# A change to a kernel

A Trainium2 kernel in raw Bass. Each change is traced through the code before it is run; then its result is given, and at the end why.

## The inputs

From the reference program:

~~~python
kernel_name = 'mk_adaln_attn_ffn_d1_seqx_r8_1b65b6'
~~~

The reference program's inputs, by name, type and shape:

~~~text
x: float32 [4, 256, 128]
cond_1024: float32 [4, 128]
L0_cond_w_q: float32 [128, 128]
L0_cond_b_q: float32 [128]
L0_cond_w_k: float32 [128, 128]
L0_cond_b_k: float32 [128]
L0_cond_w_v: float32 [128, 128]
L0_cond_b_v: float32 [128]
L0_cond_w_o: float32 [128, 128]
L0_cond_b_o: float32 [128]
L0_cond_w_f1: float32 [128, 512]
L0_cond_b_f1: float32 [512]
L0_cond_w_f2: float32 [512, 128]
L0_cond_b_f2: float32 [128]
L0_cond_w_ada: float32 [128, 768]
L0_cond_b_ada: float32 [768]
L0_attn_W_dq: float32 [128, 32]
L0_attn_W_uq: float32 [32, 128]
L0_attn_W_dkv: float32 [128, 32]
L0_attn_W_uk: float32 [32, 128]
L0_attn_W_uv: float32 [32, 128]
L0_attn_W_o: float32 [128, 128]
L0_cond2_Wx: float32 [128, 512]
L0_cond2_Wh: float32 [128, 512]
L0_cond2_b: float32 [512]
L0_ffn_w1: float32 [128, 512]
L0_ffn_b1: float32 [512]
L0_ffn_w2: float32 [512, 128]
L0_ffn_b2: float32 [128]
~~~

## The kernel

This version passes the check below. Parts that the changes do not touch are left out, as marked.

~~~python
import math
from contextlib import ExitStack
import concourse.bass as bass
from concourse import mybir
ALU = mybir.AluOpType
ACT = mybir.ActivationFunctionType
AX = mybir.AxisListType
F32 = mybir.dt.float32
F16 = mybir.dt.float16
BF16 = mybir.dt.bfloat16
B, S, D, H = 4, 256, 128, 16
HD = D // H
FF = 512
P = 128
HALVES = S // P
TILES = B * HALVES
GROUP = 4
NG = H // GROUP
FC = FF // P
VP = 32
LN_EXP = "natural_log_exp_and_others"
TANH_EXP = "exp_and_others"
EPS = 1e-7
MAX_TANH_ARG = 1.0 - 1e-5
CLIP = math.atanh(0.9999899864196777)
LN_EPS = 1e-6
TINY = EPS * EPS
SERIES_TO = 0.25
def _beta(a, b):
    return math.exp(math.lgamma(a) + math.lgamma(b) - math.lgamma(a + b))
HEADS_UP = _beta(HD / 2, 0.5) / _beta(D / 2, 0.5)
SCALE = 1.0 / math.sqrt(HD)
MASKED = -1e30
QK_SCALE = 1024.0
SLOTS = 4
(X_SQ, ARG, IS_SMALL, LN_MINUS, LN_PLUS, N_SQ, ALPHA, V_FACTOR, NORM_SQ, U_NORM,
 XY, TANH_N, Y_FACTOR, Y_SQ, X_WEIGHT, U_WEIGHT, DENOM, F1_FACTOR, ROOT, NEWTON, GUARDED) = range(21)
SMALL_COLS = 21
STEPS = 32
CHUNKS = S // STEPS
GW = 4 * B
H_SCALE = 4096.0
W_SCALE = 16.0
A_SCALE = H_SCALE * W_SCALE
BF16_PARTS = 3
BIAS_ROWS = BF16_PARTS * 4
def adaln_attention_lstm_ffn(nc, x, cond, w_q, b_q, w_k, b_k, w_v, b_v, w_o, b_o, w_f1, b_f1, w_f2, b_f2,
                             w_ada, b_ada, W_dq, W_uq, W_dkv, W_uk, W_uv, W_o, Wx, Wh, b_g, w1, b1, w2, b2, out):
    with ExitStack() as ctx:
        def sb(name, shape, dt=F32):
            return ctx.enter_context(nc.sbuf_tensor(name, shape, dt))
        def ps(name, shape, dt=F32):
            return ctx.enter_context(nc.psum_tensor(name, shape, dt))
        def sem(name):
            return ctx.enter_context(nc.semaphore(name))
        ident = sb("ident", [P, P])
# ... lines 57 to 78 left out
        wx = sb("wx", [P, 4, D])
        wh = sb("wh", [P, 4, D])
        bg = sb("bg", [1, 4, D])
        bg_rows = sb("bg_rows", [BIAS_ROWS, D], BF16)
        gate_cols = sb("gate_cols", [BIAS_ROWS, STEPS * GW], BF16)
        wox = sb("wox", [P, 4, D])
        wha = sb("wha", [P, 4, D], F16)
        whb = sb("whb", [P, 4, D], F16)
# ... lines 87 to 112 left out
        oTs = sb("oTs", [P, 2, S])
# ... lines 114 to 116 left out
        st6 = sb("st6", [P, TILES, 6])
        mv = sb("mv", [P, TILES, 2])
        nq = sb("nq", [P, 3, 3 * TILES])
        hn_x = tb[:].rearrange("p t n -> p (t n)")[:, 0:3 * TILES * H]
        hn_t = tb[:].rearrange("p t n -> p (t n)")[:, 512:512 + 3 * TILES * H]
        mx = sb("mx", [P, 2, GROUP])
        pt_mla = q_sq[:].rearrange("p a t h d -> p (a t h d)")[:, 1024:2048].rearrange("p (a n) -> p a n", a=2)
        q_tm_flat = q_tm[:].rearrange("p a t h d -> p (a t h d)")
        wdT = q_tm_flat[0:64, 0:P]
        woT = q_tm_flat[:, 0:P]
        bg_parts = p_mla[0:1].rearrange("p a n -> p (a n)").bitcast(BF16)[:, 0:BIAS_ROWS * D].rearrange("p (r n) -> p r n", n=D)
        gates = sb("gates", [P, 2, 5 * B])
        so = sb("so", [P, 2, B])
        pr = sb("pr", [P, 2, 2 * B])
        th = sb("th", [P, 2, B])
        ha = sb("ha", [P, 2, B], F16)
        hb = sb("hb", [P, 2, B], F16)
        h0 = sb("h0", [P, B])
        hist = v_tm[:].rearrange("p t n -> p (t n)").rearrange("p (t b) -> p t b", b=B)
        gel = ta[:].rearrange("p (a f) n -> p a f n", a=2)
        o_sb = tb[:, 0:2, :]
        xT = x1_tm[:].rearrange("p t n -> p (t n)")
        oT = qT[:].rearrange("p t n -> p (t n)")
        bank = ps("bank", [P, 8, 512])
        ld_x = sem("ld_x")
        ld_ada = sem("ld_ada")
        ld_qkv = sem("ld_qkv")
        ld_cff = sem("ld_cff")
        ld_mla = sem("ld_mla")
# ... lines 146 to 218 left out
        mo_turned = sem("mo_turned")
        mo_normed = sem("mo_normed")
# ... lines 221 to 223 left out
        bias_ready = sem("bias_ready")
        wo_turned = sem("wo_turned")
        woT_ready = sem("woT_ready")
        wox_mm = sem("wox_mm")
        wox_ready = sem("wox_ready")
        x_turned = sem("x_turned")
        xT_ready = sem("xT_ready")
        w_ready = sem("w_ready")
        h_ready = sem("h_ready")
        hb_ready = sem("hb_ready")
        hist_ready = sem("hist_ready")
        gates_mm = sem("gates_mm")
        gates_act = sem("gates_act")
        c_new = sem("c_new")
        th_act = sem("th_act")
        p_ready = sem("p_ready")
        ff_mm = sem("ff_mm")
        gel_ready = sem("gel_ready")
        y_mm = sem("y_mm")
        y_ready = sem("y_ready")
        stored = [sem("stored_even"), sem("stored_odd")]
        block = ctx.enter_context(nc.Block())
        qk_f = q_tm[:].rearrange("p a t h d -> p (a t h) d")
        def doubled(a):
            return a.unsqueeze(2).to_broadcast([P, TILES * H, 2, HD])
        x_tiles = x.rearrange("b (h p) d -> p (b h) d", p=P)
        x_steps = x.rearrange("b (c t) d -> b t c d", t=STEPS)
        out_steps = out.rearrange("b (c t) d -> c t b d", t=STEPS)
        def row(a):
            return a.rearrange("(a n) -> a n", a=1)
        def spread(a, n=P):
            return row(a).partition_broadcast(n).rearrange("p a n -> p (a n)")
        def column(a, c):
            return a.rearrange("(c p) -> p c", c=c)
        def flat(a):
            return a.rearrange("p t n -> p (t n)")
        UNITS = [(0, g, b, 0) for g in range(NG) for b in range(B)]
        UNITS += [(1, g, b, i) for g in range(NG) for b in range(B) for i in range(2)]
        GROUPS = [(half, g, b) for half in range(HALVES) for g in range(NG) for b in range(B)]
        FIRST_UNITS = B * NG
        SECOND_UNITS = 2 * B * NG
        ADA_PARTS = ((0, 2 * D), (2 * D, 6 * D))
        INPUTS_AT = {STEPS - 4: (0, 3), STEPS - 3: (3, 6), STEPS - 2: (6, 9)}
        free_steps = [t for t in range(S) if t % STEPS not in INPUTS_AT]
        slot_of = {t: divmod(i, 3) for i, t in enumerate(free_steps)}
        NO_SLOT = (S, 0)
        TAIL_FROM = free_steps[3 * (SECOND_UNITS + 3) + 2]
        FFN_FROM = S // 2
        FFN_EVERY = 16
        PIECES = [(c, 0, P) for c in range(CHUNKS - 1)] + [(CHUNKS - 1, 0, P - VP), (CHUNKS - 1, P - VP, P)]
        LAST = len(PIECES) - 1
        FFN_STEPS = [FFN_FROM + FFN_EVERY * c for c in range(CHUNKS - 1)] + [S - VP // B]
        ffn_of = {t0 + i: (p, i) for p, t0 in enumerate(FFN_STEPS) for i in range(min(FFN_EVERY, S - t0))}
        NO_PIECE = (LAST, S)
        def group_of(m):
            return m if m < FIRST_UNITS else FIRST_UNITS + (m - FIRST_UNITS) // 2
        def last_unit(g):
            return g if g < FIRST_UNITS else FIRST_UNITS + 2 * (g - FIRST_UNITS) + 1
        def blocks(m):
            half, g, b, i = UNITS[m]
            if half == 0:
                return [(GROUP * g + j, j, 0) for j in range(GROUP)]
            return [(GROUP * g + 2 * i + j, 2 * i + j, kc) for j in range(2) for kc in range(2)]
# ... lines 287 to 289 left out
        def _(sp):
# ... lines 291 to 316 left out
            for w_s, w_d in ((wx, Wx), (wh, Wh)):
                src = w_d.rearrange("k (g n) -> k g n", g=4)
                sp.dma_start(w_s[:, 0, :], src[:, 2, :]).then_inc(ld_rnn, 16)
                sp.dma_start(w_s[:, 1:3, :], src[:, 0:2, :]).then_inc(ld_rnn, 16)
                sp.dma_start(w_s[:, 3, :], src[:, 3, :]).then_inc(ld_rnn, 16)
            bsrc = row(b_g).rearrange("a (g n) -> a g n", g=4)
            sp.dma_start(bg[:, 0, :], bsrc[:, 2, :]).then_inc(ld_rnn, 16)
            sp.dma_start(bg[:, 1:3, :], bsrc[:, 0:2, :]).then_inc(ld_rnn, 16)
            sp.dma_start(bg[:, 3, :], bsrc[:, 3, :]).then_inc(ld_rnn, 16)
            sp.dma_start(w1s[:], w1).then_inc(ld_rnn, 16)
            sp.dma_start(b1s[:], column(b1, FC), allow_slow_non_contiguous=True).then_inc(ld_rnn, 16)
            sp.dma_start(w2s[:], w2.rearrange("(c p) d -> p c d", p=P)).then_inc(ld_rnn, 16)
            sp.dma_start(b2s[:], row(b2)).then_inc(ld_rnn, 16)
# ... lines 330 to 332 left out
            for g in range(NG):
                sp.wait_ge(qT_ready, g + 1)
                for j in range(GROUP):
                    rows = slice(SLOTS * HD * j, SLOTS * HD * (j + 1))
                    sp.dma_start(q_slab[rows, GROUP * g + j, :], qS[rows, g, :]).then_inc(slab_group[g], 16)
            sp.wait_ge(bias_part, 2 * BF16_PARTS - 1)
            sp.dma_start(bg_rows[:], bg_parts).then_inc(bias_ready, 16)
            sp.wait_ge(zeros, 3)
            sp.wait_ge(mq_ready, 2)
            for h in range(H):
                sp.dma_start(qz[h * HD:(h + 1) * HD, h, :], flat(qT[h * HD:(h + 1) * HD])).then_inc(qz_group[h // GROUP], 16)
            for p, (c, a, z) in enumerate(PIECES):
                sp.wait_ge(y_ready, p + 1)
# ... lines 346 to 349 left out
        def _(pool):
            nc.gpsimd.memset(ident[:], 0.0).then_inc(consts, 1)
            nc.gpsimd.memset(mask[:], 0.0).then_inc(consts, 1)
            nc.gpsimd.memset(gate_cols[:], 0.0).then_inc(consts, 1)
            nc.gpsimd.memset(ones[:], 1.0).then_inc(consts, 1)
            pool.wait_ge(consts, 4)
            nc.gpsimd.affine_select(out=ident[:], in_=ident[:], compare_op=ALU.not_equal, fill=1.0, base=0,
                                    pattern=[[-1, P]], channel_multiplier=1).then_inc(consts, 1)
            nc.gpsimd.affine_select(out=mask[:], in_=mask[:], compare_op=ALU.is_ge, fill=MASKED, base=0,
                                    pattern=[[0, GROUP], [-1, P]], channel_multiplier=1).then_inc(consts, 1)
            pool.wait_ge(consts, 5)
            nc.gpsimd.tensor_copy(identb[:], ident[:]).then_inc(consts, 1)
            nc.gpsimd.tensor_copy(identh[:], ident[:]).then_inc(consts, 1)
            nc.gpsimd.memset(vaug[:], 0.0).then_inc(vaug_zero, 1)
            pool.wait_ge(vaug_zero, 1)
            nc.gpsimd.memset(vaug[:, :, :, HD:HD + 1], HEADS_UP).then_inc(zeros, 1)
            nc.gpsimd.memset(q_slab, 0.0).then_inc(zeros, 1)
            for i in range(BF16_PARTS):
                nc.gpsimd.affine_select(out=gate_cols[:], in_=gate_cols[:], compare_op=ALU.not_equal, fill=1.0, base=-4 * i,
                                        pattern=[[0, STEPS], [-1, 4], [0, B]], channel_multiplier=1).then_inc(consts, 1)
                pool.wait_ge(consts, 9 + i)
            pool.wait_ge(score_mm, 2 * B * NG)
# ... lines 372 to 386 left out
        def _(act):
            act.dma_start(x_tm[:], x_tiles).then_inc(ld_x, 16)
            taken = [0, 0, 0]
            def col(k):
                return small[:, k, :]
            def root(a, y):
                taken[0] += 1
                act.wait_ge(roots_in, taken[0])
                nc.scalar.activation(y, a, ACT.Ln).then_inc(act_ch, 1)
                taken[1] += 1
                act.wait_ge(act_ch, taken[1])
                nc.scalar.activation(y, y, ACT.Exp, scale=-0.5).then_inc(roots_out, 1)
            def squared(src):
                for k in range(2):
                    taken[2] += 1
                    act.wait_ge(sq_in, taken[2])
                    ts = slice(TILES // 2 * k, TILES // 2 * (k + 1))
                    nc.scalar.activation(flat(tb[:, ts]), flat(src[:, ts]), ACT.Square).then_inc(sq_out, 1)
            def front_roots(k):
                root(col(ARG), col(ROOT))
                act.wait_ge(ratio_ready, k)
                nc.scalar.activation(col(LN_PLUS), col(ARG), ACT.Ln, bias=1.0)
                nc.scalar.activation(col(LN_MINUS), col(ARG), ACT.Ln, bias=1.0, scale=-1.0).then_inc(ln_ready, 1)
                root(col(ARG), col(ROOT))
            def join_roots(k):
                squared(ta)
                root(col(GUARDED), col(NORM_SQ))
                squared(ta)
                root(col(GUARDED), col(Y_FACTOR))
                nc.scalar.preload_act_table_set(TANH_EXP)
                act.wait_ge(tanh_in, k)
                nc.scalar.activation(col(TANH_N), col(U_NORM), ACT.Tanh).then_inc(tanh_out, 1)
            nc.scalar.preload_act_table_set(LN_EXP)
            front_roots(1)
# ... lines 421 to 435 left out
            for g in range(NG):
                act.wait_ge(q_turned, g + 1)
                nc.scalar.activation(qS[:, g, :], bank[:, NG + g, :].bitcast(F16), ACT.Copy).then_inc(qT_ready, 1)
            for w in range(2 * B * NG):
                act.wait_ge(score_mm, w + 1)
# ... lines 441 to 443 left out
                nc.scalar.activation(p_cond[w % 6], bank[:, 2 * pair:2 * pair + 2, :].rearrange("p k n -> p (k n)"),
                                     ACT.Exp, scale=SCALE / QK_SCALE ** 2).then_inc(exp_done, 1)
            for k in range(2):
                act.wait_ge(oT_mm, k + 1)
# ... lines 448 to 455 left out
            for w in (wx, bg):
                for g0, g1, f in ((0, 3, .5), (3, 4, 1.)):
                    nc.scalar.mul(w[:, g0:g1, :], w[:, g0:g1, :], A_SCALE * f).then_inc(w_ready, 1)
            for g0, g1, f in ((0, 3, .5), (3, 4, 1.)):
                nc.scalar.mul(wh[:, g0:g1, :], wh[:, g0:g1, :], W_SCALE * f).then_inc(w_ready, 1)
            act.wait_ge(w_ready, 6)
            nc.scalar.activation(wha[:].rearrange("p g n -> p (g n)"), wh[:].rearrange("p g n -> p (g n)"), ACT.Copy).then_inc(w_ready, 1)
            nc.scalar.mul(h0[:], condT[:], H_SCALE).then_inc(w_ready, 1)
            nc.scalar.preload_act_table_set(LN_EXP)
            front_roots(2)
# ... lines 466 to 477 left out
            act.wait_ge(wox_mm, 1)
            nc.scalar.activation(wox[:].rearrange("p g n -> p (g n)"), bank[:, 5, :], ACT.Copy).then_inc(wox_ready, 1)
            for k in range(2):
                act.wait_ge(co_turned, k + 1)
# ... lines 482 to 485 left out
            for k in range(2):
                act.wait_ge(x_turned, k + 1)
                nc.scalar.activation(xT[:, 512 * k:512 * k + 512], bank[:, k, :], ACT.Copy).then_inc(xT_ready, 1)
            def m_exp(m):
                act.wait_ge(mx_ready, m + 1)
                if m >= 2:
                    act.wait_ge(mt_mm, m - 1)
                n = P * (UNITS[m][0] + 1)
                for j in range(512 // n):
                    ins = nc.scalar.activation(p_mla[:, m % 2, j * n:(j + 1) * n], bank[:, m % 2, j * n:(j + 1) * n],
                                               ACT.Exp, bias=mx[:, m % 2, j:j + 1])
                ins.then_inc(mp_ready, 1)
            for m in range(FIRST_UNITS):
                m_exp(m)
            def gelu(p):
                c, a, z = PIECES[p]
                act.wait_ge(ff_mm, p + 1)
                if 2 <= p < LAST:
                    act.wait_ge(y_mm, p - 1)
                for f in range(FC):
                    nc.scalar.activation(gel[:, c % 2, f, a:z], bank[:, c % 2, f * P + a:f * P + z], ACT.Gelu,
                                         scale=1.0 / H_SCALE, bias=b1s[:, f:f + 1]).then_inc(gel_ready, 1)
            def act_jobs(t):
                m, w = slot_of.get(t, NO_SLOT)
                if w == 0 and 1 <= m <= SECOND_UNITS:
                    yield lambda: m_exp(FIRST_UNITS + m - 1)
                p, i = ffn_of.get(t, NO_PIECE)
                if i == 2:
                    yield lambda: gelu(p)
            for t in range(S):
                k = t % 2
                src = bank[:, 6 + (t // STEPS) % 2, (t % STEPS) * GW:(t % STEPS + 1) * GW]
                if t == 0:
                    act.wait_ge(c_new, 1)
                act.wait_ge(gates_mm, t + 1)
                nc.scalar.activation(gates[:, k, 0:GW], src, ACT.Tanh, scale=1.0 / A_SCALE).then_inc(gates_act, 1)
                act.wait_ge(c_new, t + 2)
                nc.scalar.activation(th[:, k, :], gates[:, 1 - k, 4 * B:5 * B], ACT.Tanh, scale=0.5).then_inc(th_act, 1)
                for job in act_jobs(t):
                    job()
            gelu(LAST)
        @block.vector
        def _(vec):
            counts = {}
            def go(ins, signal=None):
                s = dve if signal is None else signal
                ins.then_inc(s, 1)
                counts[id(s)] = counts.get(id(s), 0) + 1
                return s
            def done(s=dve):
                vec.wait_ge(s, counts[id(s)])
            def step(ins, signal=None):
                done(go(ins, signal))
            V = nc.vector
            def wide(a):
                return a.unsqueeze(2).to_broadcast([P, TILES, D])
            def statistics(src):
                for t in range(TILES):
                    go(V.bn_stats(st6[:, t, :], src[:, t, :]))
                done()
                for t in range(TILES):
                    go(V.bn_aggr(mv[:, t, :], st6[:, t, :]))
                done()
# ... lines 549 to 555 left out
            for k, (a, z) in enumerate(ADA_PARTS):
                vec.wait_ge(ada_mm, k + 1)
                V.tensor_tensor(ada4[:, a:z], bank[0:B, 1 + k, 0:z - a], ada_b[:, a:z], ALU.add).then_inc(ada_rows, 1)
            def col(k):
                return small[:, k, :]
            def rsqrt(a, y, t, asked_since=0):
                vec.wait_ge(roots_out, counts[id(roots_in)] - asked_since)
                step(V.tensor_tensor(t, y, y, ALU.mult))
                step(V.scalar_tensor_tensor(t, t, -0.5, a, ALU.mult, ALU.mult))
                step(V.scalar_tensor_tensor(y, t, 1.5, y, ALU.add, ALU.mult))
            def half(a, k):
                n = a.shape[1] // 2
                return a[:, n * k:n * (k + 1)]
            def norms(dst):
                for k in range(2):
                    vec.wait_ge(sq_out, counts[id(sq_in)] - 1 + k)
                    go(V.tensor_reduce(half(dst, k), half(tb, k), AX.X, ALU.add))
                done()
            def front(src, part):
                first = part == 0
                mean, var = mv[:, :, 0], mv[:, :, 1]
                def scaled(tiles):
                    for t in tiles:
                        go(V.scalar_tensor_tensor(ta[:, t, :], src[:, t, :], mv[:, t, 0:1], ada[:, t // HALVES, part + 1, :], ALU.subtract, ALU.mult))
# ... lines 580 to 612 left out
                step(V.tensor_scalar(col(V_FACTOR), col(V_FACTOR), CLIP, 1.0, ALU.mult, ALU.min))
            def join(src, part, dst, signal):
                norms(col(NORM_SQ))
                step(V.tensor_scalar(col(GUARDED), col(NORM_SQ), TINY, None, ALU.max), roots_in)
# ... lines 617 to 652 left out
            def head_sums(t):
                vec.wait_ge(squares, t + 1)
                go(V.tensor_reduce(hn[:, :, t, :], q_sq[:, :, t], AX.X, ALU.add))
            for t in range(TILES):
                vec.wait_ge(qkv_mm, t + 1)
                V.scalar_tensor_tensor(q_tm[:, :, t].rearrange("p a h d -> p a (h d)"),
                                       bank[:, 2 + t % 4, 0:3 * D].rearrange("p (a n) -> p a n", a=3), small[:, V_FACTOR, t:t + 1],
                                       bqkv[:], ALU.mult, ALU.add).then_inc(qkv_ready, 1)
                if t:
                    head_sums(t - 1)
# ... lines 663 to 682 left out
            vec.wait_ge(q_high, 1)
            V.tensor_tensor(q_pair[:, :, 2:SLOTS, :], doubled(q_f[:, 0:n, :]), q_pair[:, :, 0:2, :], ALU.subtract).then_inc(q_low, 1)
            vec.wait_ge(k_high, 1)
            V.tensor_tensor(k_pair[:, :, 1:SLOTS:2, :], doubled(q_f[:, n:2 * n, :]), k_pair[:, :, 0:SLOTS:2, :], ALU.subtract).then_inc(k_low, 1)
            for g in range(NG):
                vec.wait_ge(k_turned, g + 1)
                V.tensor_copy(kS[:, g, :], bank[:, g, :].bitcast(F16)).then_inc(kT_ready, 1)
            def o_copy(u):
                vec.wait_ge(pv_mm, u + 1)
                if u >= 2:
                    vec.wait_ge(o_turned, u - 1)
                V.tensor_copy(oTs[:, u % 2, :], bank[:, 4 + u % 2, 0:S]).then_inc(o_copied, 1)
            def o_norm(u):
                vec.wait_ge(o_turned, u + 1)
                g, bb = divmod(u, B)
                tr = bank[:, 6 + u % 2, 0:S].rearrange("p (h j v) -> p h j v", h=HALVES, j=GROUP)
                step(V.reciprocal(rd[:, u % 2], tr[:, :, :, HD]))
                o4 = o_tm[:].rearrange("p t (g j d) -> p t g j d", g=NG, d=HD)
                V.tensor_tensor(o4[:, HALVES * bb:HALVES * bb + HALVES, g], tr[:, :, :, 0:HD],
                                rd[:, u % 2].unsqueeze(3).to_broadcast([P, HALVES, GROUP, HD]), ALU.mult).then_inc(o_normed, 1)
            for u in range(B * NG):
                o_copy(u)
# ... lines 705 to 718 left out
            def f1_copy(t):
                vec.wait_ge(f1_turned, t + 1)
                if t >= 2:
                    vec.wait_ge(f2_tile, t - 1)
                V.tensor_copy(f1T[t % 2], bank[:, 4 + t % 2, :]).then_inc(f1T_ready, 1)
            for t in range(TILES):
                vec.wait_ge(f1_mm, t + 1)
                if t >= 2:
                    vec.wait_ge(f1_norm, t - 1)
                    vec.wait_ge(f1_turned, t - 1)
                V.tensor_tensor(f1_tm[t % 2], bank[:, 2 + t % 2, :], bf1_all[:], ALU.add).then_inc(f1_biased, 1)
                if t:
                    f1_copy(t - 1)
# ... lines 732 to 747 left out
            def m_max(m):
                half = UNITS[m][0]
                n = P * (half + 1)
                vec.wait_ge(ms_mm, m + 1)
                if m >= 2:
                    vec.wait_ge(mp_ready, m - 1)
                V.tensor_reduce(mx[:, m % 2, 0:512 // n], bank[:, m % 2, :].rearrange("p (j n) -> p j n", n=n), AX.X, ALU.max,
                                negate=True).then_inc(mx_ready, 1)
            def m_weights(m):
                vec.wait_ge(mt_mm, m + 1)
                if m >= 2:
                    vec.wait_ge(mpv_mm, m - 1)
                V.tensor_copy(pt_mla[:, m % 2, :], bank[:, 2 + m % 2, :]).then_inc(mt_ready, 1)
            def m_out(g):
                vec.wait_ge(mpv_mm, last_unit(g) + 1)
                if g >= 2:
                    vec.wait_ge(mo_turned, g - 1)
                V.tensor_copy(oTs[:, g % 2, 0:P], bank[:, 4, 0:P]).then_inc(mo_copied, 1)
            def m_norm(g):
                half, hg, b = GROUPS[g]
                vec.wait_ge(mo_turned, g + 1)
                tr = bank[:, 5, 0:P].rearrange("p (j v) -> p j v", j=GROUP)
                step(V.reciprocal(rdm[:, g % 2], tr[:, :, HD]))
                o4 = o_tm[:].rearrange("p t (g j d) -> p t g j d", g=NG, d=HD)
                V.tensor_tensor(o4[:, HALVES * b + half, hg], tr[:, :, 0:HD],
                                rdm[:, g % 2].unsqueeze(2).to_broadcast([P, GROUP, HD]), ALU.mult).then_inc(mo_normed, 1)
            def m_oT(half):
                vec.wait_ge(moT_mm, half + 1)
                for a, z in ((0, STEPS), (STEPS, P)):
                    V.tensor_copy(oT[:, half * 512 + a * B:half * 512 + z * B].rearrange("p (t b) -> p t b", b=B),
                                  bank[:, 0, :].rearrange("p (b t) -> p t b", b=B)[:, a:z, :]).then_inc(moT_ready, 1)
            m_max(0)
            for m in range(FIRST_UNITS):
                if m + 1 < FIRST_UNITS:
                    m_max(m + 1)
                m_weights(m)
                if m >= 1:
                    m_out(m - 1)
                if m >= 2:
                    m_norm(m - 2)
            m_out(FIRST_UNITS - 1)
            m_norm(FIRST_UNITS - 2)
            m_norm(FIRST_UNITS - 1)
            step(V.memset(gates[:], 0.0), c_new)
            m_oT(0)
            def result(p):
                c, a, z = PIECES[p]
                vec.wait_ge(y_mm, p + 1)
                vec.wait_ge(ld_xtb, 64)
                if 2 <= p < LAST:
                    vec.wait_ge(stored[c % 2], 16 * (c // 2))
                V.tensor_tensor(o_sb[a:z, c % 2, :], bank[a:z, 2 + c % 2, 0:D], x_tb[a:z, c, :], ALU.add).then_inc(y_ready, 1)
            def vec_jobs(t):
                m, w = slot_of.get(t, NO_SLOT)
                if w == 2 and m < SECOND_UNITS:
                    yield lambda: m_max(FIRST_UNITS + m)
                if w == 0 and 2 <= m <= SECOND_UNITS + 1:
                    yield lambda: m_weights(FIRST_UNITS + m - 2)
                if w == 1 and m >= 4 and m % 2 == 0 and m <= SECOND_UNITS + 2:
                    yield lambda: m_out(FIRST_UNITS + (m - 4) // 2)
                if w == 1 and m >= 5 and m % 2 == 1 and m <= SECOND_UNITS + 3:
                    yield lambda: m_norm(FIRST_UNITS + (m - 5) // 2)
                if t == TAIL_FROM + 1:
                    yield lambda: m_oT(1)
                p, i = ffn_of.get(t, NO_PIECE)
                if i == 7:
                    yield lambda: result(p)
            for t in range(S):
                k = t % 2
                vec.wait_ge(gates_act, t + 1)
                V.scalar_tensor_tensor(pr[:, k, :], gates[:, k, B:3 * B], 1.0, gates[:, k, 3 * B:5 * B], ALU.add, ALU.mult).then_inc(p_ready, 1)
                V.tensor_scalar(so[:, k, :], gates[:, k, 0:B], 1.0, 0.5 * H_SCALE, ALU.add, ALU.mult)
                vec.wait_ge(p_ready, t + 1)
                V.scalar_tensor_tensor(gates[:, 1 - k, 4 * B:5 * B], pr[:, k, B:2 * B], 0.5, pr[:, k, 0:B], ALU.mult, ALU.add).then_inc(c_new, 1)
                vec.wait_ge(th_act, t + 1)
                V.tensor_tensor(ha[:, k, :], so[:, k, :], th[:, k, :], ALU.mult).then_inc(h_ready, 1)
                hs = hist[:, t, :]
                V.tensor_tensor(hs, so[:, k, :], th[:, k, :], ALU.mult).then_inc(hist_ready, 1)
                vec.wait_ge(hist_ready, t + 1)
                V.tensor_tensor(hb[:, k, :], hs, ha[:, k, :], ALU.subtract).then_inc(hb_ready, 1)
                for job in vec_jobs(t):
                    job()
            result(LAST)
        @block.tensor
        def _(pe):
            T = nc.tensor
            pe.wait_ge(consts, 5)
            pe.wait_ge(ld_ada, 48)
            T.transpose(bank[:, 0, 0:B], cond4[:], ident[0:B, 0:B]).then_inc(cond_t, 1)
            pe.wait_ge(cond_ready, 1)
            for k, (a, z) in enumerate(ADA_PARTS):
                T.matmul(bank[0:B, 1 + k, 0:z - a], condT[:], ada_w[:, a:z], start=True, stop=True).then_inc(ada_mm, 1)
            def turn8(src, base, signal, ready=None, count=0):
                for k in range(2):
                    if ready is not None:
                        pe.wait_ge(ready, count + k + 1)
                    for t in range(4):
                        ins = T.transpose(bank[:, base + k, t * P:(t + 1) * P], src(4 * k + t), ident[:])
                    ins.then_inc(signal, 1)
# ... lines 847 to 849 left out
            for t in range(TILES):
                pe.wait_ge(vT_ready, 1 + t // 4)
                if t >= 4:
                    pe.wait_ge(qkv_ready, t - 3)
                T.matmul(bank[:, 2 + t % 4, 0:3 * D], vT[:, t, :], wqkv[:].rearrange("p a n -> p (a n)"), start=True, stop=True).then_inc(qkv_mm, 1)
            pe.wait_ge(consts, 8)
            for pair, low, base, signal in ((q_pair, q_low, NG, q_turned), (k_pair, k_low, 0, k_turned)):
                pe.wait_ge(low, 1)
                stacks = pair.rearrange("p (t g j) s d -> p t g (j s d)", t=TILES, g=NG)
                for g in range(NG):
# ... lines 860 to 862 left out
            def scores(w):
# ... lines 864 to 867 left out
                if w % (2 * B) == 0:
                    pe.wait_ge(slab_group[g], 16 * GROUP)
                if w == 1:
                    pe.wait_ge(kT_ready, NG)
# ... lines 872 to 876 left out
            def values(u, kc):
                g, bb = divmod(u, B)
                if kc == 0:
                    pe.wait_ge(exp_done, 2 * u + 2)
                    if u >= 2:
                        pe.wait_ge(o_copied, u - 1)
                for j in range(GROUP):
                    ins = T.matmul(bank[VP * j:VP * j + VP, 4 + u % 2, 0:S], vaug[:, HALVES * bb + kc, GROUP * g + j, :],
                                   p_cond[(2 * u + j // 2) % 6][:, (2 * kc + j % 2) * S:(2 * kc + j % 2 + 1) * S],
                                   start=(kc == 0), stop=(kc == 1), tile_position=(0, VP * j))
                if kc == 1:
                    ins.then_inc(pv_mm, 1)
            def o_turn(u):
                pe.wait_ge(o_copied, u + 1)
                if u >= 2:
                    pe.wait_ge(o_normed, u - 1)
                for half in range(HALVES):
                    ins = T.transpose(bank[:, 6 + u % 2, half * P:(half + 1) * P], oTs[:, u % 2, half * P:(half + 1) * P], ident[:])
                ins.then_inc(o_turned, 1)
            pe.wait_ge(kT_ready, 2)
            pe.wait_ge(vaug_ready, 1)
            N = 2 * B * NG
# ... lines 899 to 907 left out
            def o_project(k):
                pe.wait_ge(oT_ready, k + 1)
                for t in range(4 * k, 4 * k + 4):
                    ins = T.matmul(bank[:, 2 + k, (t % 4) * P:(t % 4 + 1) * P], vT[:, t, :], wo_c[:], start=True, stop=True)
                ins.then_inc(attn_mm, 1)
            def oT_half(k):
                pe.wait_ge(o_normed, B * NG - (B // 2) * (1 - k))
                for t in range(4):
                    ins = T.transpose(bank[:, 4 * (1 - k), t * P:(t + 1) * P], o_tm[:, 4 * k + t, :], ident[:])
                ins.then_inc(oT_mm, 1)
# ... lines 918 to 924 left out
            pe.wait_ge(ld_mla, 16 * 6)
            T.transpose(bank[0:64, 4, 0:P], wd[:].rearrange("p a n -> p (a n)"), ident[:]).then_inc(wd_turned, 1)
            pe.wait_ge(wdT_ready, 1)
            for i, (rows, w) in enumerate(((slice(0, 32), wu[0:32, 0, :]), (slice(32, 64), wu[32:64, 0, :]), (slice(32, 64), wu[32:64, 1, :]))):
# ... lines 929 to 932 left out
            def f1_product(t):
                if t >= 2:
                    pe.wait_ge(f1_biased, t - 1)
                T.matmul(bank[:, 2 + t % 2, :], vT[:, t, :], wf1[:], start=True, stop=True).then_inc(f1_mm, 1)
            def f1_turn(t):
                pe.wait_ge(f1_biased, t + 1)
                if t >= 2:
                    pe.wait_ge(f1T_ready, t - 1)
                for f in range(FC):
                    ins = T.transpose(bank[:, 4 + t % 2, f * P:(f + 1) * P], f1_tm[t % 2][:, f * P:(f + 1) * P], ident[:])
                ins.then_inc(f1_turned, 1)
            def f2_product(t):
                pe.wait_ge(f1T_ready, t + 1)
                for f in range(FC):
                    ins = T.matmul(bank[:, 6 + t // 4, (t % 4) * P:(t % 4 + 1) * P], f1T[t % 2][:, f * P:(f + 1) * P],
                                   wf2[:, f, :], start=(f == 0), stop=(f == FC - 1))
                ins.then_inc(f2_tile, 1)
# ... lines 950 to 957 left out
            pe.wait_ge(f1_norm, TILES)
            T.transpose(bank[:, 4, 0:P], wo_m[:], ident[:]).then_inc(wo_turned, 1)
            pe.wait_ge(woT_ready, 1)
            T.matmul(bank[:, 5, :], woT, wx[:].rearrange("p g n -> p (g n)"), start=True, stop=True).then_inc(wox_mm, 1)
            turn8(lambda t: v_tm[:, t, :], 0, co_turned, cond_out)
            pe.wait_ge(w_mla_ready, 2)
            for j, signal in ((0, mq_mm), (1, mk_mm)):
                for k in range(2):
                    pe.wait_ge(co_ready, k + 1)
                    T.matmul(bank[:, 2 + 2 * j + k, :], w_mla[:, j, :], flat(vT[:, 4 * k:4 * k + 4, :]), start=True, stop=True).then_inc(signal, 1)
            for k in range(2):
                for t in range(4):
# ... lines 970 to 992 left out
            def m_turn(m, blocks=range(4)):
                if blocks[0] == 0:
                    pe.wait_ge(mp_ready, m + 1)
                    if m >= 2:
                        pe.wait_ge(mt_ready, m - 1)
                for i in blocks:
                    ins = T.transpose(bank[:, 2 + m % 2, i * P:(i + 1) * P], p_mla[:, m % 2, i * P:(i + 1) * P], ident[:])
                if blocks[-1] == 3:
                    ins.then_inc(mt_mm, 1)
            def m_values(m, parts=range(4)):
                half, _, b, _ = UNITS[m]
                g = group_of(m)
                if parts[0] == 0:
                    pe.wait_ge(mt_ready, m + 1)
                    if g >= 1:
                        pe.wait_ge(mo_copied, g)
                for i in parts:
                    h, j, kc = blocks(m)[i]
                    ins = T.matmul(bank[VP * j:VP * j + VP, 4, 0:P], vaug[:, HALVES * b + kc, h, :], pt_mla[:, m % 2, i * P:(i + 1) * P],
                                   start=(kc == 0), stop=(kc == half), tile_position=(0, VP * j))
                if parts[-1] == 3:
                    ins.then_inc(mpv_mm, 1)
            def m_back(g):
                pe.wait_ge(mo_copied, g + 1)
                if g >= 1:
                    pe.wait_ge(mo_normed, g)
                T.transpose(bank[:, 5, 0:P], oTs[:, g % 2, 0:P], ident[:]).then_inc(mo_turned, 1)
            def m_turn_out(half):
                pe.wait_ge(mo_normed, (half + 1) * FIRST_UNITS)
                for b in range(B):
                    ins = T.transpose(bank[:, 0, b * P:(b + 1) * P], o_tm[:, HALVES * b + half, :], ident[:])
                ins.then_inc(moT_mm, 1)
            def inputs_of(c, parts):
                acc = bank[:, 6 + c % 2, :]
                by_gate = acc.rearrange("p (t g b) -> p t g b", g=4, b=B)
                cols = slice(c * P, (c + 1) * P)
                for i in parts:
                    if i == 0:
                        T.matmul(acc, bg_rows[:], gate_cols[:], start=True, stop=True, skip_group_check=True)
                    elif i <= 4:
                        T.matmul(by_gate[:, :, i - 1, :], wx[:, i - 1, :], xT[:, cols], start=False, stop=True, skip_group_check=True)
                    else:
                        if i == 5 and c in (0, 1, 4):
                            pe.wait_ge(moT_ready, (1, 2, None, None, 4)[c])
                        T.matmul(by_gate[:, :, i - 5, :], wox[:, i - 5, :], oT[:, cols], start=False, stop=True, skip_group_check=True)
            pe.wait_ge(ld_xtb, 64)
            for k in range(2):
                pe.wait_ge(co_ready, k + 1)
                for t in range(4):
                    ins = T.transpose(bank[:, k, t * P:(t + 1) * P], x_tb[:, 4 * k + t, :], ident[:])
                ins.then_inc(x_turned, 1)
            pe.wait_ge(mv_ready, 1)
            pe.wait_ge(bias_ready, 16)
            pe.wait_ge(consts, 11)
            pe.wait_ge(xT_ready, 2)
            inputs_of(0, range(0, 5))
            pe.wait_ge(mk_ready, 2)
            pe.wait_ge(qz_group[0], 16 * GROUP)
            pe.wait_ge(zeros, 4)
            m_scores(0)
            for m in range(FIRST_UNITS):
                if m + 1 < FIRST_UNITS:
                    if (m + 1) % B == 0:
                        pe.wait_ge(qz_group[(m + 1) // B], 16 * GROUP)
                    m_scores(m + 1)
                if m >= 1:
                    m_values(m - 1)
                m_turn(m)
                if m >= 2:
                    m_back(m - 2)
            m_values(FIRST_UNITS - 1)
            m_back(FIRST_UNITS - 2)
            m_back(FIRST_UNITS - 1)
            m_turn_out(0)
            pe.wait_ge(wox_ready, 1)
            inputs_of(0, range(5, 9))
            pe.wait_ge(w_ready, 9)
            def ffn_up(p, fs=range(FC)):
                c, a, z = PIECES[p]
                if fs[0] == 0:
                    pe.wait_ge(hist_ready, STEPS * c + z // B)
                    if p >= 2:
                        pe.wait_ge(gel_ready, FC * (p if p == LAST else p - 1))
                for f in fs:
                    ins = T.matmul(bank[:, c % 2, f * P + a:f * P + z], w1s[:, f * P:(f + 1) * P],
                                   hist[:, c * STEPS + a // B:c * STEPS + z // B, :].rearrange("p t b -> p (t b)"), start=True, stop=True)
                if fs[-1] == FC - 1:
                    ins.then_inc(ff_mm, 1)
            def ffn_down(p, parts):
                c, a, z = PIECES[p]
                y = bank[a:z, 2 + c % 2, 0:D]
                at = dict(tile_position=(0, a)) if z - a <= VP else {}
                for i in parts:
                    if i == 0:
                        if 2 <= p < LAST:
                            pe.wait_ge(y_ready, p - 1)
                        T.matmul(y, ones[:, a:z], b2s[:], start=True, stop=False, **at)
                        T.matmul(y, oT[:, c * P + a:c * P + z], wo_m[:], start=False, stop=False, **at)
                    else:
                        pe.wait_ge(gel_ready, FC * p + i)
                        ins = T.matmul(y, gel[:, c % 2, i - 1, a:z], w2s[:, i - 1, :], start=False, stop=(i == FC), **at)
                if parts[-1] == FC:
                    ins.then_inc(y_mm, 1)
            def pe_jobs(t):
                m, w = slot_of.get(t, NO_SLOT)
                if w == 0 and 3 <= m <= SECOND_UNITS + 2:
                    yield lambda: m_values(FIRST_UNITS + m - 3, range(3, 4))
                if w == 0 and m < SECOND_UNITS:
                    yield lambda: m_scores(FIRST_UNITS + m, 0)
                if w == 0 and m >= 5 and m % 2 == 1 and m <= SECOND_UNITS + 3:
                    yield lambda: m_back(FIRST_UNITS + (m - 5) // 2)
                if w == 1 and m < SECOND_UNITS:
                    yield lambda: m_scores(FIRST_UNITS + m, 1)
                if w == 1 and 1 <= m <= SECOND_UNITS:
                    yield lambda: m_turn(FIRST_UNITS + m - 1, range(0, 1))
                if w == 2 and 1 <= m <= SECOND_UNITS:
                    yield lambda: m_turn(FIRST_UNITS + m - 1, range(1, 4))
                if w == 2 and 2 <= m <= SECOND_UNITS + 1:
                    yield lambda: m_values(FIRST_UNITS + m - 2, range(0, 3))
                if t == TAIL_FROM:
                    yield lambda: m_turn_out(1)
                if t % STEPS in INPUTS_AT and t < S - STEPS:
                    yield lambda: inputs_of(t // STEPS + 1, range(*INPUTS_AT[t % STEPS]))
                p, i = ffn_of.get(t, NO_PIECE)
                if i in (0, 1):
                    yield lambda: ffn_up(p, range(2 * i, 2 * i + 2))
                if i in (2, 3, 4):
                    yield lambda: ffn_down(p, (range(0, 1), range(1, 3), range(3, 5))[i - 2])
            for t in range(S):
                k = (t + 1) % 2
                acc = bank[:, 6 + (t // STEPS) % 2, (t % STEPS) * GW:(t % STEPS + 1) * GW]
                if t:
                    pe.wait_ge(h_ready, t)
                def add(w, h):
                    for g in range(4):
                        ins = T.matmul(acc[:, g * B:(g + 1) * B], w[:, g, :], h, start=False, stop=True, skip_group_check=True)
                    return ins
                if t == 0:
                    add(wh, h0[:]).then_inc(gates_mm, 1)
                else:
                    add(wha, ha[:, k, :])
                    add(whb, ha[:, k, :])
                    pe.wait_ge(hb_ready, t)
                    add(wha, hb[:, k, :]).then_inc(gates_mm, 1)
                for job in pe_jobs(t):
                    job()
            ffn_down(LAST, range(0, 1))
            ffn_up(LAST)
            ffn_down(LAST, range(1, FC + 1))
_INS = ['x', 'cond_1024', 'L0_cond_w_q', 'L0_cond_b_q', 'L0_cond_w_k', 'L0_cond_b_k', 'L0_cond_w_v', 'L0_cond_b_v',
        'L0_cond_w_o', 'L0_cond_b_o', 'L0_cond_w_f1', 'L0_cond_b_f1', 'L0_cond_w_f2', 'L0_cond_b_f2', 'L0_cond_w_ada',
        'L0_cond_b_ada', 'L0_attn_W_dq', 'L0_attn_W_uq', 'L0_attn_W_dkv', 'L0_attn_W_uk', 'L0_attn_W_uv', 'L0_attn_W_o',
        'L0_cond2_Wx', 'L0_cond2_Wh', 'L0_cond2_b', 'L0_ffn_w1', 'L0_ffn_b1', 'L0_ffn_w2', 'L0_ffn_b2']
def kernel(**inputs):
    import numpy as np
    import concourse.bacc as bacc
# ... lines 1149 to 1151 left out
    for name in _INS:
        a = np.ascontiguousarray(inputs[name])
        arrays[f"in_{name}"] = a
        args.append(nc.dram_tensor(f"in_{name}", a.shape, mybir.dt.from_np(a.dtype), kind="ExternalInput").ap())
    args.append(nc.dram_tensor("out_y", (B, S, D), F32, kind="ExternalOutput").ap())
# ... lines 1157 to 1160 left out
~~~

## The check

Each version is built for the chip and then run in the instruction-level simulator with its race detector on. The run must end, and the outputs must be finite and agree with the reference within bounds. A version can fail by a data race, a semaphore race, a deadlock, NaN or inf, wrong values, a read of memory that it has not written, or a refusal by the build. The simulator fills memory that was never written with NaN and refuses most reads of bytes that still belong to an earlier tile. The race detector takes semaphore waits and drains, with what follows from them, as order. Queue order serves between TensorE's matmuls and transposes, except in the row-tile case below; on another engine it does not order a compute instruction's write after an earlier compute instruction's read, whatever the distance. It also counts as data races, when nothing orders them, two engines on one PSUM bank and 32-partition quadrant, reads included; two matmuls from different row tiles of one tiling mode into one bank and quadrant; and two Pool instructions in which different Q7 cores both read or both write the same 16 partitions, the cores being counted from each operand's start partition. A wait on an engine's compute instruction covers its earlier compute instructions. Most reads of SBUF or PSUM bytes last written under another tensor's name are refused, padding included.

## Change 1, to the kernel above

~~~diff
--- before.py
+++ after.py
@@ -126,11 +126,10 @@
         woT = q_tm_flat[:, 0:P]
         bg_parts = p_mla[0:1].rearrange("p a n -> p (a n)").bitcast(BF16)[:, 0:BIAS_ROWS * D].rearrange("p (r n) -> p r n", n=D)
         gates = sb("gates", [P, 2, 5 * B])
-        so = sb("so", [P, 2, B])
         pr = sb("pr", [P, 2, 2 * B])
-        th = sb("th", [P, 2, B])
-        ha = sb("ha", [P, 2, B], F16)
-        hb = sb("hb", [P, 2, B], F16)
+        h_fac = sb("h_fac", [P, 2, B, 3])
+        h_off = sb("h_off", [P, 2, B, 3], F16)
+        h_low = sb("h_low", [P, 2, B, 3], F16)
         h0 = sb("h0", [P, B])
         hist = v_tm[:].rearrange("p t n -> p (t n)").rearrange("p (t b) -> p t b", b=B)
         gel = ta[:].rearrange("p (a f) n -> p a f n", a=2)
@@ -233,8 +232,11 @@
         hb_ready = sem("hb_ready")
         hist_ready = sem("hist_ready")
         gates_mm = sem("gates_mm")
+        out_mm = sem("out_mm")
         gates_act = sem("gates_act")
+        out_act = sem("out_act")
         c_new = sem("c_new")
+        so_ready = sem("so_ready")
         th_act = sem("th_act")
         p_ready = sem("p_ready")
         ff_mm = sem("ff_mm")
@@ -518,9 +520,11 @@
                 if t == 0:
                     act.wait_ge(c_new, 1)
                 act.wait_ge(gates_mm, t + 1)
-                nc.scalar.activation(gates[:, k, 0:GW], src, ACT.Tanh, scale=1.0 / A_SCALE).then_inc(gates_act, 1)
+                nc.scalar.activation(gates[:, k, B:GW], src[:, B:GW], ACT.Tanh, scale=1.0 / A_SCALE).then_inc(gates_act, 1)
+                act.wait_ge(out_mm, t + 1)
+                nc.scalar.activation(gates[:, k, 0:B], src[:, 0:B], ACT.Tanh, scale=1.0 / A_SCALE).then_inc(out_act, 1)
                 act.wait_ge(c_new, t + 2)
-                nc.scalar.activation(th[:, k, :], gates[:, 1 - k, 4 * B:5 * B], ACT.Tanh, scale=0.5).then_inc(th_act, 1)
+                nc.scalar.activation(h_fac[:, k, :, 1], gates[:, 1 - k, 4 * B:5 * B], ACT.Tanh, scale=0.5).then_inc(th_act, 1)
                 for job in act_jobs(t):
                     job()
             gelu(LAST)
@@ -788,7 +792,11 @@
             m_out(FIRST_UNITS - 1)
             m_norm(FIRST_UNITS - 2)
             m_norm(FIRST_UNITS - 1)
+            go(V.memset(h_fac[:], 0.0))
+            go(V.memset(h_off[:], 0.0))
             step(V.memset(gates[:], 0.0), c_new)
+            done()
+            step(V.memset(h_off[:, :, :, 0], -1.0))
             m_oT(0)
             def result(p):
                 c, a, z = PIECES[p]
@@ -816,15 +824,17 @@
                 k = t % 2
                 vec.wait_ge(gates_act, t + 1)
                 V.scalar_tensor_tensor(pr[:, k, :], gates[:, k, B:3 * B], 1.0, gates[:, k, 3 * B:5 * B], ALU.add, ALU.mult).then_inc(p_ready, 1)
-                V.tensor_scalar(so[:, k, :], gates[:, k, 0:B], 1.0, 0.5 * H_SCALE, ALU.add, ALU.mult)
                 vec.wait_ge(p_ready, t + 1)
                 V.scalar_tensor_tensor(gates[:, 1 - k, 4 * B:5 * B], pr[:, k, B:2 * B], 0.5, pr[:, k, 0:B], ALU.mult, ALU.add).then_inc(c_new, 1)
+                vec.wait_ge(out_act, t + 1)
+                V.tensor_scalar(h_fac[:, k, :, 2], gates[:, k, 0:B], 1.0, 0.5 * H_SCALE, ALU.add, ALU.mult).then_inc(so_ready, 1)
+                vec.wait_ge(so_ready, t + 1)
                 vec.wait_ge(th_act, t + 1)
-                V.tensor_tensor(ha[:, k, :], so[:, k, :], th[:, k, :], ALU.mult).then_inc(h_ready, 1)
-                hs = hist[:, t, :]
-                V.tensor_tensor(hs, so[:, k, :], th[:, k, :], ALU.mult).then_inc(hist_ready, 1)
-                vec.wait_ge(hist_ready, t + 1)
-                V.tensor_tensor(hb[:, k, :], hs, ha[:, k, :], ALU.subtract).then_inc(hb_ready, 1)
+                V.tensor_tensor(h_off[:, k, :, 2], h_fac[:, k, :, 2], h_fac[:, k, :, 1], ALU.mult).then_inc(h_ready, 1)
+                vec.wait_ge(h_ready, t + 1)
+                V.tensor_tensor_scan(h_low[:, k].rearrange("p b s -> p (b s)"), h_fac[:, k].rearrange("p b s -> p (b s)"),
+                                     h_off[:, k].rearrange("p b s -> p (b s)"), 0.0, ALU.mult, ALU.subtract).then_inc(hb_ready, 1)
+                V.tensor_tensor(hist[:, t, :], h_fac[:, k, :, 2], h_fac[:, k, :, 1], ALU.mult).then_inc(hist_ready, 1)
                 for job in vec_jobs(t):
                     job()
             result(LAST)
@@ -1123,17 +1133,23 @@
                 acc = bank[:, 6 + (t // STEPS) % 2, (t % STEPS) * GW:(t % STEPS + 1) * GW]
                 if t:
                     pe.wait_ge(h_ready, t)
-                def add(w, h):
-                    for g in range(4):
+                def add(w, h, gs):
+                    for g in gs:
                         ins = T.matmul(acc[:, g * B:(g + 1) * B], w[:, g, :], h, start=False, stop=True, skip_group_check=True)
                     return ins
+                inner, out_gate = range(1, 4), range(0, 1)
                 if t == 0:
-                    add(wh, h0[:]).then_inc(gates_mm, 1)
+                    add(wh, h0[:], inner).then_inc(gates_mm, 1)
+                    add(wh, h0[:], out_gate).then_inc(out_mm, 1)
                 else:
-                    add(wha, ha[:, k, :])
-                    add(whb, ha[:, k, :])
+                    high, low = h_off[:, k, :, 2], h_low[:, k, :, 2]
+                    add(wha, high, inner)
+                    add(whb, high, inner)
+                    add(wha, high, out_gate)
+                    add(whb, high, out_gate)
                     pe.wait_ge(hb_ready, t)
-                    add(wha, hb[:, k, :]).then_inc(gates_mm, 1)
+                    add(wha, low, inner).then_inc(gates_mm, 1)
+                    add(wha, low, out_gate).then_inc(out_mm, 1)
                 for job in pe_jobs(t):
                     job()
             ffn_down(LAST, range(0, 1))
~~~

### Trace

1. The diff, hunk by hunk.
 - Tiles: `so`, `th`, `ha`, `hb` go. `h_fac` [P,2,B,3] fp32, `h_off` and `h_low` (both fp16) come in.
 - Semaphores `out_mm`, `out_act`, `so_ready` are added.
 - ACT loop: the gate Tanh is split into columns B:GW (after `gates_mm`) and 0:B (after `out_mm`). The cell Tanh now writes `h_fac[:, k, :, 1]`.
 - Vector before the loop: memsets of `h_fac`, `h_off` and `gates`, then -1.0 into `h_off[:, :, :, 0]`.
 - Vector loop: the output-gate factor moves after `c_new`, the low part comes from a scan, and `hist` is written last.
 - PE loop: `add` takes a gate list. Gates 1 to 3 signal `gates_mm` and gate 0 signals `out_mm`, all in bank 6 or 7.

2. Space. Per partition the removed tiles hold 32+32+16+16 = 96 bytes and the new ones hold 96+48+48 = 192. Growth is 96 bytes; the total cannot be formed because allocations are left out, and the growth is small. Three semaphores are added; the full list is partly left out.

3. Initialisation. `go(V.memset(h_fac[:], 0.0))` and `go(V.memset(h_off[:], 0.0))` increment `dve`. Next comes `step(V.memset(gates[:], 0.0), c_new)`, which waits for c_new = 1. `done()` then waits for both `dve` counts before the -1.0 write, so that write is ordered after the zeroing. The last `step` waits for it as well. Could ACT touch `h_fac` before it is zeroed? ACT waits `c_new >= 1`, and a wait on an engine's compute instruction covers its earlier compute ones. Every slot the scan reads is written: slot 0 of `h_fac` is 0, slot 1 of `h_off` is 0, slot 0 of `h_off` is -1.

4. Scan arithmetic. The operation is state = factor * state - offset, along 12 elements per partition. For one batch column: 0*prev - (-1) = 1; then th*1 - 0 = th; then so*th - ha. Slot 2 is the residual of the fp32 product against its fp16 rounding, the same value as the old `hb`. The reset in slot 0 stops carry from one b to the next, provided values are finite, which they are. Both inputs are SBUF tensors spanning partitions 0 to 127, so their start quadrants agree. The fp16 output is in SBUF, so the PSUM write-dtype rule does not apply. The Trainium skill does not say whether a builder objects to a scan with an fp16 output; this leaves a small doubt.

5. Vector chain at t=0, k=0. `pr` follows `gates_act >= 1` and reads `gates[:, 0, B:3B]` and `gates[:, 0, 3B:5B]`. Columns B:4B come from the first ACT instruction, 4B:5B from the zeroing. Column 0:B is not read until `out_act >= 1`. `so_ready >= 1` and `th_act >= 1` precede the product, and `h_ready >= 1` precedes the scan. Each same-engine read-after-write has a semaphore wait, as the Trainium skill's VectorE page requires. `hist` reads only `h_fac`, which is already ordered.

6. Reuse two steps later, at t=100. Does the write of `h_fac[:, 0, :, 2]` race the `hist` read of t=98, now that `hist_ready` is no longer awaited by Vector? At t=99 Vector itself waits `p_ready >= 100`, whose instruction comes after the `hist` write of t=98, and that covers the earlier one. ACT's write of `h_fac[:, 0, :, 1]` at t=100 waits `c_new >= 102`, the cell update of t=100, issued later still. PE reads `h_off[:, 0, :, 2]` of t=98 in its step 99. Vector overwrites it at t=100 after `gates_act >= 101`, which follows `gates_mm >= 101`, a step-100 matmul. The same path protects `h_low`. These reuses hold.

7. Deadlock. In step t, PE gives `gates_mm` and then `out_mm` without waiting in between. ACT does both Tanhs before waiting `c_new >= t+2`. Vector gives `c_new` before it waits `out_act`. For t=255, ACT waits `c_new >= 257`, against 1+256 increments. `out_mm` reaches 256 and is awaited up to 256. No cycle appears in these lines. `ffn_up(LAST)` still gets `hist_ready` up to 256.

8. PE operands. The moving operand `h_off[:, k, :, 2]` is [128, 4] fp16 with a step of 3 elements, from element-aligned addresses; partitions come from dim 0. It is legal. The h0 case keeps fp32 with `wh`.

9. PSUM in the split, at t=0. Vector is idle on this bank. PE issues:
 `add(wh, h0[:], inner).then_inc(gates_mm, 1)`
 `add(wh, h0[:], out_gate).then_inc(out_mm, 1)`
 Both write `acc = bank[:, 6, 0:16]`, the first to columns 4:16 and the second to 0:4, on all 128 partitions. ACT does `act.wait_ge(gates_mm, t + 1)` with value 1, then `nc.scalar.activation(gates[:, k, B:GW], src[:, B:GW], ...)`, reading bank 6 columns 4:16 on all quadrants. Is the gate-0 matmul ordered with that read?

10. Order in each direction. The `gates_mm` increment rides on the g=3 matmul, which precedes the gate-0 matmul in the queue, so ACT's wait does not cover the latter. `act.wait_ge(out_mm, t + 1)` stands after the first Tanh, so it orders only the second. In the other direction PE has no wait between the two `add` calls; nothing makes it wait for `gates_act`. TensorE write and ScalarE read are thus unordered on one bank and four quadrants. Disjoint columns do not help: the Trainium skill's PSUM page states that different addresses in one bank and quadrant still collide, with PSUM_COLLISION and wrong data.

11. Middle trip, t=100. `acc` is bank 6 + (100//32)%2 = 7, columns 64:80. `add(wha, low, inner).then_inc(gates_mm, 1)` brings `gates_mm` to 101. Immediately `add(wha, low, out_gate)` writes 64:68 of bank 7 while ACT may read 68:80 there. Last trip, t=255: bank 7, columns 496:512, same pair. It repeats at every step.

12. Was this absent before? One `gates_mm` increment followed all the step's matmuls. The next recurrent write into the bank waited `h_ready`, which follows `th_act`, an ACT instruction after the Tanh. `inputs_of(t // STEPS + 1, ...)` writes the other of banks 6 and 7. So the overlap is created by the split.

13. Weighing. The scan, the initial fills, the reuse two steps later and the waits hold on the printed lines. The unordered TensorE write and ScalarE read of bank 6 exists from t=0, independent of schedule, and the detector counts it. A build refusal of the fp16 scan would come earlier but has no support in the code. The forecast is a data race on bank 6, between the gate-0 matmul and the first gate Tanh.

Verdict before the run: it fails with a data race (chance of passing: 3 in 100).

### Result

The version failed with a data race.

~~~text
PsumBankConflict: PSUM bank conflict (core 0): Activation READ(bank) and the earlier PE WRITE(bank) both use PSUM bank 6, partitions 0-31, and nothing orders them: the earlier instruction is PE instruction #678 and engine Activation is only synchronized with PE instructions through #677.
Prior Instruction I-7547 :  PE Matmult out=[dt.float32@bank_set+3072:[[4096, 128], [1, 4]]] in=[dt.float32@h0_set:[[4, 128], [1, 4]], dt.float32@wh_set:[[512, 128], [1, 128]]] start_tensor_calc=False stop_tensor_calc=True tile_size=(128, 128) tile_position=(0, 0)  update:S[out_mm]++1
Current Instruction I-576 : ACT Activation wait:S[gates_mm]>=1 out=[dt.float32@gates_set+4:[[40, 128], [1, 12]]] in=[dt.float32@bank_set+3076:[[4096, 128], [1, 12]], 0, 0.0000152587890625, 0] func=ActivationFunctionType.Tanh  update:S[gates_act]++1
~~~

## Trying a fix

Steps 9 and 10 found this fault: I-7547, PE #678, is the gate-0 matmul that signals `out_mm`, and I-576 waits only `gates_mm>=1`, hence PE through #677. Both trips of the branch need PE to await `gates_act`; awaiting `out_mm` in ACT would cancel the split.

~~~diff
--- before.py
+++ after.py
@@ -1141,4 +1141,5 @@
                 if t == 0:
                     add(wh, h0[:], inner).then_inc(gates_mm, 1)
+                    pe.wait_ge(gates_act, t + 1)
                     add(wh, h0[:], out_gate).then_inc(out_mm, 1)
                 else:
@@ -1150,4 +1151,5 @@
                     pe.wait_ge(hb_ready, t)
                     add(wha, low, inner).then_inc(gates_mm, 1)
+                    pe.wait_ge(gates_act, t + 1)
                     add(wha, low, out_gate).then_inc(out_mm, 1)
                 for job in pe_jobs(t):
~~~

PE now writes gate 0 only after the first Tanh has read the bank, and the second Tanh still waits `out_mm`. The high gate-0 products precede `gates_mm` in the queue. No cycle shows: the first Tanh needs `gates_mm`, given before the new wait, and ACT jobs of the previous step need earlier PE jobs. Later `gates_act` increments follow the wait. The main remaining risk is the scan, whose arithmetic and fp16 output the first fault hid. Chance of passing: 85 in 100.

The patched version passed the check.

The run confirms the new order and the scan, its fp16 output included; the patched version was not run on a chip. The patch cures the fault, at t=0 and in the later steps, and gives up the overlap of the last gate-0 product with the first Tanh. "PE now writes gate 0 only after the first Tanh" is false for t≥1: the high products come earlier. ACT could await `out_mm` before that Tanh, losing its early start.

## Why change 1 failed

The deciding rule is in the check and on the PSUM page: two engines on one bank and quadrant must be ordered, disjoint columns included. Before the change one signal followed all of a step's gate matmuls, and the next ones waited for a result computed after the Tanh.

By the PSUM page a chip can be harmed too: an overlap in time raises PSUM_COLLISION and colliding reads mostly get wrong data. Whether the two overlap in time here was not measured.

The trace in hindsight. The forecast was right, and by the real cause: steps 9 and 10 decided it, and they hold. The message names exactly this pair. Recounted: 96 bytes removed and 192 added; bank 7, columns 64:80 at t=100; columns 496:512 at t=255; `c_new` 257 = 1+256. Step 4 left open whether a builder objects to a scan with fp16 output; the failing version reached the race check and the patched version keeps that scan, so the build accepts it. The scan's values and the two-step reuses of steps 4 and 6 also stand unchanged in the patched version. No second fault showed.

To carry over. When one completion signal for several matmuls is split so that a reader can start early, check that the matmuls still to come write a different PSUM bank or quadrant from the one being read, or wait for that read; disjoint columns are not enough.
